# A change to a kernel

A Trainium2 kernel in Tile for eight cores. Each change is traced through the code before it is run; then its result is given, and at the end why.

## The inputs

From the reference program:

~~~python
kernel_name = 'mk_early_fusion_d1_tok_img1024_r4_a51727'
~~~

The reference program's inputs, by name, type and shape, before any split over the cores:

~~~text
x: bfloat16 [16, 3, 96, 96]
txt: bfloat16 [16, 77, 256]
L0_tok_W: bfloat16 [256, 768]
L0_tok_b: bfloat16 [256]
L0_tok_pos_embd: bfloat16 [1, 36, 256]
L0_attn_ln_gamma: bfloat16 [256]
L0_attn_ln_beta: bfloat16 [256]
L0_attn_W_in: bfloat16 [256, 1160]
L0_attn_b_in: bfloat16 [1160]
L0_attn_A_log: bfloat16 [8]
L0_attn_D_skip: bfloat16 [8]
L0_attn_dt_bias: bfloat16 [8]
L0_attn_W_out: bfloat16 [512, 256]
L0_attn_b_out: bfloat16 [256]
L0_ffn_Wr: bfloat16 [8, 256]
L0_ffn_br: bfloat16 [8]
L0_ffn_W1: bfloat16 [8, 1024, 256]
L0_ffn_b1: bfloat16 [8, 1024]
L0_ffn_W2: bfloat16 [8, 256, 1024]
L0_ffn_b2: bfloat16 [8, 256]
L0_ffn_gamma: bfloat16 [256]
L0_ffn_beta: bfloat16 [256]
~~~

## The kernel

This version passes the check below.

~~~python
from contextlib import ExitStack
from concourse import mybir
import concourse.bass as bass
F32 = mybir.dt.float32
BF = mybir.dt.bfloat16
AF = mybir.ActivationFunctionType
ALU = mybir.AluOpType
ALL8 = ("core_a", "core_b", "hbm")
GROUPS = [list(range(8))]
T = 113
NI = 36
NS = 2
D = 256
H = 8
E = 8
NC = 3
CI = 16
CAP = NC * CI
EPS = 1e-5
MARK = 1024.0
BACK = 2.0
FIRST = 2.0
STEP = 2
TUNE = {
    "xin": 0.03, "wtT": 0.71, "pos": -9.85, "txt": -1.16, "win": -0.89, "gb": -5.41, "small": 6.67, "wr": -16.04, "wout": -3.12,
    "w1T": -4.39, "brb": -6.3, "b1n": -3.63, "late": 10.99, "xrr0": -4.76, "xp0": -15.49, "xT0": -8.28, "xrr1": -13.62,
    "xp1": -2.97, "xT1": 4.14, "hps0": -4.88, "h0": -4.24, "hps1": -8.51, "h1": -15.73, "gbp": -11.08, "gbc": -0.34, "expA": -14.31,
    "dident": -2.54, "wst": 1.63, "wmv": -0.08, "wrc": -2.05, "wrp": -68.87, "wrT": 11.41, "b1p": 4.88, "b1c": 4.97, "link": 7.37,
    "l10st": -2.36, "l10mv": 36.66, "rr0l": 3.16, "rr0": 4.85, "xh0": 27.13, "ub1_0": 4.37, "ub0_0": 34, "uTa0": 0.22, "uTb0": 0.39,
    "dtp0": 347.7, "da10": -9.64, "da20": -8.61, "da30": -11.88, "dt0": -15.11, "dA0": -18.41, "Rt0_0": 19.42, "Rt2_0": -8.18,
    "Rt4_0": 0.86, "Rt6_0": -0.72, "bc0": 26.97, "bcs0": -39.05, "gp0": -2.41, "gm0": -1.3, "xsp0": 15.45, "xs0": 7.37,
    "dtx0_0": 4.54, "dtx4_0": 29.24, "z0_0": 12.76, "z1_0": 5.68, "z2_0": 17.32, "z3_0": 3.33, "ez10": 17.74, "ez20": 27.25,
    "ez30": -3.84, "sz0": -5.92, "dp0_0": 9.39, "E0_0": 4.92, "M0_0": 0.55, "dp1_0": 13.25, "E1_0": 44.1, "M1_0": 3.01,
    "r10l": 0.76, "r10": 14, "s1a0": 5.27, "s1b0": 4.99, "hp0": -1.96, "y0_0": 2.19, "y1_0": 5.49, "op00": 2.58, "gt0_0": 14.14,
    "op10": 3.38, "gt1_0": 2.81, "op20": -1.28, "h20": 11.44, "l20st": 9.73, "l20mv": 3.16, "h2T0": -3.6, "tT0": 1.8, "r20l": 7.43,
    "r20": 1.75, "lg0": 8.32, "lgs0": 2.08, "m80": -0.79, "m8p0": -1.99, "rep0": 10.19, "sel0": 2.03, "cp0": 3.76, "tgb0": 1.95,
    "P0_0": 10.65, "xcp00_0": 7.83, "xc00_0": -1.58, "xcp01_0": 0.4, "xc01_0": 8.45, "P1_0": 15.67, "xcp10_0": -27.68,
    "xc10_0": -35.74, "xcp11_0": -2.57, "xc11_0": -56.08, "xg0s": -5.32, "xg0": 3.79, "ov0": -46.15, "nv0": -8.87, "ex0": -3.74,
    "ex20": -3.49, "sm0": -8.67, "exb0": -4.61, "Pw0_0": -11.9, "Pw1_0": 5.17, "Pw2_0": -3.43, "h2b0": -3.34, "PTp0": 3.49,
    "PT0,GT0": 7.31, "l11st": 1.2, "l11mv": 2.46, "rr1l": 5.55, "rr1": 4.07, "xh1": -1.88, "ub1_1": -0.81, "ub0_1": 4.68,
    "uTa1": -0.61, "uTb1": 0.21, "dtp1": -1.29, "da11": -9.87, "da21": -0.91, "da31": -1.41, "dt1": -0.37, "dA1": 1.65,
    "Rt0_1": -97.23, "Rt2_1": -93.83, "Rt4_1": -3.72, "Rt6_1": 2.49, "bc1": -53.57, "bcs1": -3.52, "gp1": -8.31, "gm1": -11.77,
    "xsp1": -93.16, "xs1": 3.56, "dtx0_1": -71.47, "dtx4_1": -6.77, "z0_1": 4.32, "z1_1": 1, "z2_1": 0.73, "z3_1": -0.82,
    "ez11": -1.75, "ez21": 0.57, "ez31": 10.1, "sz1": -5.6, "dp0_1": -122.38, "E0_1": -19.59, "M0_1": -20.84, "dp1_1": -0.91,
    "E1_1": 1.71, "M1_1": -59.33, "r11l": -1.21, "r11": -2.46, "s1a1": 3.8, "s1b1": 11.56, "hp1": -0.87, "y0_1": 6.18,
    "y1_1": -19.06, "op01": -176.36, "gt0_1": 7.36, "op11": -5.87, "gt1_1": -1.31, "op21": -1.21, "h21": -0.93, "l21st": -10.01,
    "l21mv": -8.75, "h2T1": -1.55, "tT1": 4.77, "r21l": -5.79, "r21": -7.87, "lg1": -4.72, "lgs1": -6.39, "m81": -0.91,
    "m8p1": -6.01, "rep1": -5.46, "sel1": -6.91, "cp1": -15.06, "tgb1": -0.83, "P0_1": 0.1, "xcp00_1": -18.23, "xc00_1": -0.79,
    "xcp01_1": 0.14, "xc01_1": -3.48, "P1_1": -32.09, "xcp10_1": -38.53, "xc10_1": -0.92, "xcp11_1": -25.64, "xc11_1": 1.74,
    "xg1s": 1.1, "xg1": -1.11, "ov1": -0.38, "nv1": -18.96, "ex1": 0.14, "ex21": -6.81, "exb1": -11.19, "Pw0_1": -1.99,
    "Pw1_1": -14.46, "Pw2_1": -1.03, "h2b1": -1.71, "PTp1": -197.81, "PT1,GT1": -15.5, "cnt": -9.89, "cnts": -1.09,
    "tgb0,tgb1": -5.66, "hp0_0,ffn": -2.42, "hT0_0": -18.95, "hp1_0,ffn": -5.12, "hT1_0": -5.07, "hp2_0,ffn": -4.69, "hT2_0": -0.55,
    "hp3_0,ffn": 0.68, "hT3_0": 0.92, "hp4_0,ffn": 5.13, "hT4_0": 0.68, "hp5_0,ffn": -1.33, "hT5_0": -5.96, "hp6_0,ffn": -7.97,
    "hT6_0": -3.01, "hp7_0,ffn": -8.47, "hT7_0": -10.96, "oc0_0_0,ffn00": -22.36, "oc1_0_0,ffn01": -2.08, "oc2_0_0,ffn02": -5.41,
    "oc0_2_0,ffn00": -10.15, "oc1_2_0,ffn01": -6.29, "oc2_2_0,ffn02": -0.04, "oc0_4_0,ffn00": -6.15, "oc1_4_0,ffn01": -9.65,
    "oc2_4_0,ffn02": -3.41, "oc0_6_0,ffn00": -16.24, "oc1_6_0,ffn01": -18.94, "oc2_6_0,ffn02": -11.36, "oca0_0": -15.6,
    "oca1_0": -6.72, "oca2_0": -4.92, "og0s": -6.29, "og0": -6.24, "hp0_1,ffn": -52.24, "hT0_1": -10.4, "hp1_1,ffn": -10.86,
    "hT1_1": -8.65, "hT2_1": -4.71, "hp3_1,ffn": -3.4, "hT3_1": 4.07, "hp4_1,ffn": -1.47, "hT4_1": -3.31, "hp5_1,ffn": -9.38,
    "hT5_1": -7.87, "hp6_1,ffn": -11.22, "hT6_1": -3.06, "hp7_1,ffn": -5.63, "hT7_1": -1.03, "oc0_0_1,ffn10": -6.76,
    "oc1_0_1,ffn11": -75.32, "oc2_0_1,ffn12": -69.52, "oc0_2_1,ffn10": -30.98, "oc1_2_1,ffn11": -7.6, "oc2_2_1,ffn12": 5.57,
    "oc0_4_1,ffn10": 24.14, "oc1_4_1,ffn11": -0.54, "oc2_4_1,ffn12": -6.95, "oc0_6_1,ffn10": 3.06, "oc1_6_1,ffn11": 0.95,
    "oc2_6_1,ffn12": 3.01, "oca0_1": -5.93, "oca1_1": 1.69, "oca2_1": 7.72, "og1s": -0.12, "og1": 7.03, "yc00": -161.84,
    "yc0": 4.82, "l30st": -0.04, "l30mv": -25.02, "r30l": -11.85, "r30": -18.18, "q20": -3.93, "fin0": -17.34, "fg0s": -11.61,
    "fg0": -5.6, "-": -9.63, "yc01": -4.21, "yc1": -14, "l31st": -9.09, "l31mv": 1.48, "r31l": -8.68, "r31": -0.55, "q21": 1.96,
    "fin1": -0.55, "fg1s": -8.45, "fg1": -1.62, "-": 0.02,
}
class Plan:
    BANKS = 7
    SLACK = 0.1
    def __init__(self):
        self.ops, self.last_w, self.readers, self.users = [], {}, {}, {}
    def __call__(self, eng, dur, fn, r=(), w=(), bank=(), bonus=0.0):
        n = len(self.ops)
        deps = set()
        for t in r:
            deps.add(self.last_w[t])
        for t in w:
            if t in self.last_w:
                deps.add(self.last_w[t])
            deps.update(self.readers.get(t, ()))
        for t in r:
            self.readers.setdefault(t, set()).add(n)
        for t in w:
            self.last_w[t] = n
            self.readers[t] = set()
        for b in bank:
            self.users.setdefault(b, []).append(n)
        deps.discard(n)
        alts = dict(eng) if isinstance(eng, dict) else {eng: dur}
        self.ops.append(dict(alts=alts, many=isinstance(eng, dict), fn=fn, deps=deps, bank=tuple(bank), bonus=bonus, name=",".join(w)))
        return n
    @staticmethod
    def hop(a, b):
        if a == "PE" and b == "PE":
            return 0.0
        if a in ("DMA", "NET"):
            return 0.03
        return 0.2 if a == "PE" else 0.18 if b == "PE" else 0.135
    def order(self):
        ops = self.ops
        succ = [[] for _ in ops]
        for n, o in enumerate(ops):
            for d in o["deps"]:
                succ[d].append(n)
        level = [0.0] * len(ops)
        for n in reversed(range(len(ops))):
            o = ops[n]
            e, d = min(o["alts"].items(), key=lambda a: a[1])
            level[n] = d + max([level[m] + self.hop(e, next(iter(ops[m]["alts"]))) for m in succ[n]], default=0.0)
        rank = [level[n] + ops[n]["bonus"] + TUNE.get(ops[n]["name"], 0.0) for n in range(len(ops))]
        start, end, eng = {}, {}, {}
        free = {}
        left = {b: len(u) for b, u in self.users.items()}
        slot, slots = {}, [(0.0, i) for i in range(self.BANKS)]
        todo = set(range(len(ops)))
        while todo:
            best = None
            cand = {}
            for n in todo:
                o = ops[n]
                if any(d not in end for d in o["deps"]):
                    continue
                new = [b for b in o["bank"] if b not in slot]
                if len(slots) < len(new):
                    continue
                choice = None
                for e, dur in o["alts"].items():
                    t = max([end[d] + self.hop(eng[d], e) for d in o["deps"]], default=0.0)
                    if new:
                        t = max(t, sorted(slots)[len(new) - 1][0] + 0.1)
                    if e == "ALL":
                        t = max([t] + list(free.values()))
                    elif e not in ("DMA", "NET"):
                        t = max(t, free.get(e, 0.0))
                    if choice is None or t + dur < choice[0] - 0.02:
                        choice = (t + dur, t, e)
                cand.setdefault(choice[2], []).append((choice[1], n, choice[0]))
            for e, cs in cand.items():
                pick = None
                for t, n, done in sorted(cs, key=lambda c: -rank[c[1]]):
                    if pick is None or done <= pick[0] + self.SLACK:
                        pick = (t, n, e, done)
                if best is None or pick < best:
                    best = pick
            t, n, e, done = best
            o = ops[n]
            todo.remove(n)
            start[n], end[n], eng[n] = t, done, e
            for x in free if e == "ALL" else (e,):
                free[x] = done
            for b in o["bank"]:
                if b not in slot:
                    slots.sort()
                    slot[b] = slots.pop(0)[1]
                left[b] -= 1
                if left[b] == 0:
                    slots.append((max(end[u] for u in self.users[b]), slot[b]))
        self.start, self.end, self.slot, self.eng = start, end, slot, eng
        return sorted(range(len(ops)), key=lambda n: (start[n], n))
def input_shard_spec():
    return {
        "x": (ALL8, None, None, None),
        "txt": (ALL8, None, None),
    }
def kernel(tc, ins, outs):
    nc = tc.nc
    ET = mybir.EngineType
    with tc.sbuf_pool(name="sb", bufs=1) as sb, tc.psum_pool(name="ps", bufs=1) as ps:
        xg = [sb.tile([128, E, 2, CAP], BF, name=f"xg{b}") for b in range(NS)]
        og = [sb.tile([128, NC, D], BF, name=f"og{b}") for b in range(NS)]
        fg = [sb.tile([T, 8, D], BF, name=f"fg{b}") for b in range(NS)]
        with tc.manual_schedule(engines={ET.PE, ET.Activation, ET.DVE, ET.Pool, ET.SP}):
            with ExitStack() as stack:
                _body(tc, nc, ins, outs[0], sb, ps, stack, xg, og, fg)
def _body(tc, nc, ins, out, sb, ps, stack, xg, og, fg):
    V, S, G, PE = nc.vector, nc.scalar, nc.gpsimd, nc.tensor
    identb = sb.tile([128, 128], BF, name="identb")
    V.memset(identb[:], 0.0)
    ones = sb.tile([128, 128], BF, name="ones")
    V.memset(ones[:], 1.0)
    G.affine_select(out=identb[:], in_=identb[:], compare_op=ALU.not_equal, fill=1.0, base=0,
                    pattern=[[-1, 128]], channel_multiplier=1)
    xin = sb.tile([36, 16 * 96], BF, name="xin")
    nc.sync.dma_start(out=xin[:], in_=ins["x"].rearrange("b c (hp i) w -> (b c hp) (i w)", i=16))
    wtT = sb.tile([128, 6, D], BF, name="wtT")
    nc.sync.dma_start_transpose(out=wtT[:], in_=ins["L0_tok_W"][:, :])
    S.preload_act_table_set("natural_log_exp_and_others")
    base = sb.tile([T, NS, D], BF, name="base")
    G.dma_start(out=base[NI:T, :, :], in_=ins["txt"].rearrange("b t d -> t b d"))
    pos = sb.tile([NI, D], BF, name="pos")
    G.dma_start(out=pos[:], in_=ins["L0_tok_pos_embd"][0])
    tokb = sb.tile([NI, D], BF, name="tokb")
    G.dma_start(out=tokb[:], in_=ins["L0_tok_b"][None, :].to_broadcast([NI, D]))
    R_BIN, R_DTB, R_BOUT, R_GAM, R_BET, R_END = 0, 1160, 1168, 1424, 1680, 1936
    rows = sb.tile([128, R_END], BF, name="rows")
    V.memset(rows[:, 0:R_GAM], 0.0)
    def row(off, key, n):
        src = ins[key][None, :] if len(ins[key].shape) == 1 else ins[key][:, :]
        nc.sync.dma_start(out=rows[0:1, off:off + n], in_=src)
    def load(shape, name, src, trans=False):
        x = sb.tile(shape, BF, name=name)
        (nc.sync.dma_start_transpose if trans else nc.sync.dma_start)(out=x[:], in_=src)
        return x
    win = load([128, 2, 1160], "win", ins["L0_attn_W_in"].rearrange("(a p) k -> p a k", p=128))
    row(R_GAM, "L0_attn_ln_gamma", 256)
    row(R_BET, "L0_attn_ln_beta", 256)
    row(R_BIN, "L0_attn_b_in", 1160)
    row(R_DTB, "L0_attn_dt_bias", 8)
    alog = load([T, H], "alog", ins["L0_attn_A_log"][None, :].to_broadcast([T, H]))
    dsk = load([T, H], "dsk", ins["L0_attn_D_skip"][None, :].to_broadcast([T, H]))
    wr = load([E, D], "wr", ins["L0_ffn_Wr"][:, :])
    wout = load([128, 4, D], "wout", ins["L0_attn_W_out"].rearrange("(a p) k -> p a k", p=128))
    row(R_BOUT, "L0_attn_b_out", 256)
    mine = nc.sync.partition_id()
    w1T = load([128, 2, 1024], "w1T", ins["L0_ffn_W1"][bass.ds(mine, 1)].rearrange("o f d -> (o f) d"), trans=True)
    brb = load([T, E], "brb", ins["L0_ffn_br"][None, :].to_broadcast([T, E]))
    w2T = load([128, 8, D], "w2T", ins["L0_ffn_W2"][bass.ds(mine, 1)].rearrange("o d f -> (o d) f"), trans=True)
    b1n = load([8, 128], "b1n", ins["L0_ffn_b1"][bass.ds(mine, 1)].rearrange("o (a p) -> (o a) p", p=128))
    b2a = load([E, D], "b2a", ins["L0_ffn_b2"][:, :])
    gamf = load([T, D], "gamf", ins["L0_ffn_gamma"][None, :].to_broadcast([T, D]))
    betf = load([T, D], "betf", ins["L0_ffn_beta"][None, :].to_broadcast([T, D]))
    epsc = sb.tile([T, 1], F32, name="epsc")
    V.memset(epsc[:], EPS)
    epsq = sb.tile([T, 1], F32, name="epsq")
    V.memset(epsq[:], EPS * EPS)
    m8p = sb.tile([T, NS, 8], F32, name="m8p")
    V.memset(m8p[:], 3.0e38)
    trile = sb.tile([T, T + 1], BF, name="trile")
    G.affine_select(out=trile[:], in_=ones[:T, :T + 1], compare_op=ALU.is_ge, fill=0.0, base=0,
                    pattern=[[1, T + 1]], channel_multiplier=-1)
    trigt = sb.tile([T, T], BF, name="trigt")
    G.affine_select(out=trigt[:], in_=ones[:T, :T], compare_op=ALU.is_gt, fill=0.0, base=0,
                    pattern=[[-1, T]], channel_multiplier=1)
    rankm = sb.tile([T, T], BF, name="rankm")
    G.affine_select(out=rankm[:], in_=trile[:, :T], compare_op=ALU.not_equal, fill=MARK, base=0,
                    pattern=[[1, T]], channel_multiplier=-1)
    iot = sb.tile([T, CAP], F32, name="iot")
    G.iota(iot[:], pattern=[[1, CAP]], base=int(MARK), channel_multiplier=0, allow_small_or_imprecise_dtypes=True)
    identf = sb.tile([T, T], F32, name="identf")
    G.tensor_copy(out=identf[:], in_=identb[:T, :T])
    dident = sb.tile([T, H, T], BF, name="dident")
    expA = sb.tile([T, H], F32, name="expA")
    dummy = ps.tile([128, 512], F32, name="warm", tag="warm")
    onef = sb.tile([T, 1], F32, name="onef")
    V.memset(onef[:], 1.0)
    over = sb.tile([T, NS], F32, name="over")
    op = Plan()
    B, shapes = {}, {}
    def bank(name, shape, dt=F32):
        shapes[name] = (shape, dt)
        return name
    def pe(*ns):
        return sum(max(n * 0.00052, 0.026) for n in ns)
    for name, t in (("xin", 2.3), ("wtT", 4.03), ("pos", 4.3), ("txt", 4.1), ("win", 6.05), ("gb", 6.1), ("small", 6.4),
                    ("wr", 6.8), ("wout", 8.8), ("w1T", 11.8), ("brb", 11.9), ("w2T", 14.2), ("b1n", 14.4), ("late", 15.7)):
        op("DMA", t, None, w=(name,))
    def copy(e, out, in_):
        (S.copy if e == "ACT" else V.tensor_copy if e == "DVE" else G.tensor_copy)(out=out, in_=in_)
    ENG = {"DVE": V, "POOL": G}
    def sbt(shape, dt, name):
        return sb.tile(shape, dt, name=name)
    xrr = sbt([36, 2, 6, 128], BF, "xrr")
    xinv = xin[:].rearrange("q (ih i w j) -> q ih w i j", ih=2, w=6, j=16)
    xT = sbt([128, 2, 6, T + 1], BF, "xT")
    V.memset(xT[:, :, :, NI:], 0.0)
    for ih in range(2):
        xpb = bank(f"xp{ih}", [128, 6, 36], BF)
        def f(ih=ih):
            V.tensor_copy(out=xrr[:, ih].rearrange("q w (i j) -> q w i j", j=16), in_=xinv[:, ih])
        op("DVE", 0.27, f, r=("xin",), w=(f"xrr{ih}",))
        def f(ih=ih, xpb=xpb):
            for w in range(6):
                PE.transpose(B[xpb][:, w, :], xrr[:, ih, w], identb[:36, :36])
        op("PE", 0.18, f, r=(f"xrr{ih}",), w=(f"xp{ih}",), bank=(xpb,))
        def f(ih=ih, xpb=xpb):
            (V.tensor_copy if ih == 0 else S.copy)(out=xT[:, ih, :, 0:NI].rearrange("p g (hp w) -> p g hp w", w=6),
                                                   in_=B[xpb][:].rearrange("p w (g hp) -> p g hp w", hp=6))
        op("DVE" if ih == 0 else "ACT", 0.29 if ih == 0 else 0.23, f, r=(f"xp{ih}",), w=(f"xT{ih}",), bank=(xpb,))
    def f():
        V.tensor_tensor(out=base[0:NI], in0=pos[:].unsqueeze(1).to_broadcast([NI, NS, D]),
                        in1=tokb[:].unsqueeze(1).to_broadcast([NI, NS, D]), op=ALU.add)
    op("DVE", 0.34, f, r=("pos",), w=("base",))
    for b in range(NS):
        hb = bank(f"h{b}", [T, D])
        def f(b=b, hb=hb):
            for kk in range(6):
                PE.matmul(B[hb][:], lhsT=xT[:, kk % 2, b * 3 + kk // 2, 0:T], rhs=wtT[:, kk], start=(kk == 0), stop=False)
        op("PE", 0.65 if b else 1.19, f, r=("xT0", "xT1", "wtT"), w=(f"hps{b}",), bank=(hb,))
        def f(b=b, hb=hb):
            PE.matmul(B[hb][:], lhsT=identb[:T, :T], rhs=base[:, b], start=False, stop=True)
        op("PE", 0.11, f, r=("base", "txt", f"hps{b}"), w=(f"h{b}",), bank=(hb,))
    gbc = sbt([128, 4], F32, "gbc")
    gbb = bank("gbp", [128, 4])
    def f():
        for i, off in enumerate((R_GAM, R_GAM + 128, R_BET, R_BET + 128)):
            PE.matmul(B[gbb][:, i:i + 1], lhsT=rows[0:1, off:off + 128], rhs=ones[0:1, 0:1], start=True, stop=True)
    op("PE", 0.15, f, r=("gb",), w=("gbp",), bank=(gbb,))
    op("ACT", 0.06, lambda: S.copy(out=gbc[:], in_=B[gbb][:]), r=("gbp",), w=("gbc",), bank=(gbb,))
    b1c = sbt([128, 8], F32, "b1c")
    wrT = sbt([128, 2, 8], F32, "wrT")
    op("ACT", 0.1, lambda: S.activation(out=expA[:], in_=alog[:], func=AF.Exp), r=("small",), w=("expA",))
    op("POOL", 1.65, lambda: G.tensor_tensor(out=dident[:], in0=identb[:T, :T].unsqueeze(1).to_broadcast([T, H, T]),
                                             in1=dsk[:].unsqueeze(2).to_broadcast([T, H, T]), op=ALU.mult),
       r=("small",), w=("dident",))
    wst = sbt([E, 6], F32, "wst")
    wmv = sbt([E, 2], F32, "wmv")
    wrc = sbt([E, D], F32, "wrc")
    op("DVE", 0.335, lambda: V.bn_stats(out=wst[:], in_=wr[:]), r=("wr",), w=("wst",))
    op("DVE", 0.075, lambda: V.bn_aggr(out=wmv[:], in_=wst[:]), r=("wst",), w=("wmv",))
    op("DVE", 0.27, lambda: V.tensor_scalar(out=wrc[:], in0=wr[:], scalar1=wmv[:, 0:1], scalar2=None, op0=ALU.subtract),
       r=("wmv",), w=("wrc",))
    wrb = bank("wrp", [128, 2, 8])
    def f():
        for k in range(2):
            PE.transpose(B[wrb][:, k, :], wrc[:, k * 128:(k + 1) * 128], identf[:8, :8])
    op("PE", 0.2, f, r=("wrc",), w=("wrp",), bank=(wrb,))
    op("DVE", 0.08, lambda: V.tensor_copy(out=wrT[:], in_=B[wrb][:]), r=("wrp",), w=("wrT",), bank=(wrb,))
    b1b = bank("b1p", [128, 8], BF)
    op("PE", 0.05, lambda: PE.transpose(B[b1b][:], b1n[:], identb[:8, :8]), r=("b1n",), w=("b1p",), bank=(b1b,))
    op("DVE", 0.075, lambda: V.tensor_copy(out=b1c[:], in_=B[b1b][:]), r=("b1p",), w=("b1c",), bank=(b1b,))
    def stats(eng_src, src, nm, r, bank=()):
        st = sbt([T, 6], F32, nm + "st")
        mv = sbt([T, 2], F32, nm + "mv")
        op("DVE", 0.335, lambda: V.bn_stats(out=st[:], in_=src()), r=r, w=(nm + "st",), bank=bank)
        op("DVE", 0.075, lambda: V.bn_aggr(out=mv[:], in_=st[:]), r=(nm + "st",), w=(nm + "mv",))
        return mv
    def rsqrt(mv, mvt, nm, scale=1.0, bias=None):
        o = sbt([T, 1], F32, nm)
        op("ACT", 0.19, lambda: S.activation(out=o[:], in_=mv[:, 1:2], func=AF.Ln, scale=scale, bias=(bias or epsc)[:]),
           r=(mvt,), w=(nm + "l",))
        op("ACT", 0.095, lambda: S.activation(out=o[:], in_=o[:], func=AF.Exp, scale=-0.5), r=(nm + "l",), w=(nm,))
        return o
    link = []
    def f():
        link.append(stack.enter_context(tc.collective(replica_groups=GROUPS, shared_outs=[t[:] for t in xg + og + fg], sems=6)))
    op("POOL", 0.2, f, r=("w1T", "w2T"), w=("link",))
    def send(i, dst, src, r, w, lat, **pattern):
        def f():
            cc = link[0]
            inc = cc.remote_dma_broadcast_einops(dst, src, remote_sem=cc.sems[i], **pattern)
            cc.wait_inc(cc.sems[i], inc, acquire=[dst])
        op("POOL", 0.1, f, r=r + ("link",), w=(w + "s",))
        op("NET", lat, None, r=(w + "s",), w=(w,))
    def mixer(b):
        n = lambda x: f"{x}{b}"
        hb = n("h")
        mv = stats(None, lambda: B[hb][:], n("l1"), (n("h"),), (hb,))
        rr = rsqrt(mv, n("l1") + "mv", n("rr"), scale=1.0 + EPS, bias=epsq)
        xh = sbt([T, D], BF, n("xh"))
        op("DVE", 0.45, lambda: V.tensor_scalar(out=xh[:], in0=B[hb][:], scalar1=mv[:, 0:1], scalar2=rr[:], op0=ALU.subtract, op1=ALU.mult),
           r=(n("h"), n("rr")), w=(n("xh"),), bank=(hb,))
        uT = sbt([128, 2, T + 1], BF, n("uT"))
        ub = [bank(n(f"ub{k}_"), [128, T + 1], BF) for k in range(2)]
        for k in (1, 0):
            op("PE", pe(113), lambda k=k: PE.transpose(B[ub[k]][:, 0:T], xh[:, k * 128:(k + 1) * 128], identb[:T, :T]),
               r=(n("xh"),), w=(n(f"ub{k}_"),), bank=(ub[k],))
        op("DVE", 0.245, lambda: V.tensor_scalar(out=uT[:, 0, 0:T], in0=B[ub[0]][:, 0:T], scalar1=gbc[:, 0:1], scalar2=gbc[:, 2:3], op0=ALU.mult, op1=ALU.add),
           r=(n("ub0_"), "gbc"), w=(n("uTa"),), bank=(ub[0],))
        op("ACT", 0.33, lambda: S.activation(out=uT[:, 1, 0:T], in_=B[ub[1]][:, 0:T], func=AF.Identity, scale=gbc[:, 1:2], bias=gbc[:, 3:4]),
           r=(n("ub1_"), "gbc"), w=(n("uTb"),), bank=(ub[1],))
        U = (n("uTa"), n("uTb"), "win", "small")
        db = bank(n("dtp"), [T, H])
        def f():
            PE.matmul(B[db][:], lhsT=ones[:, :T], rhs=rows[:, R_DTB:R_DTB + 8], start=True, stop=False)
            PE.matmul(B[db][:], lhsT=ones[:, :T], rhs=rows[:, R_BIN + 1152:R_BIN + 1160], start=False, stop=False)
            for k in range(2):
                PE.matmul(B[db][:], lhsT=uT[:, k, 0:T], rhs=win[:, k, 1152:1160], start=False, stop=(k == 1))
        op("PE", 0.15, f, r=U, w=(n("dtp"),), bank=(db,))
        da = sbt([T, H], F32, n("dta"))
        dt = sbt([T, H], F32, n("dt"))
        dA = sbt([T, H], F32, n("dA"))
        op("ACT", 0.06, lambda: S.activation(out=da[:], in_=B[db][:], func=AF.Abs), r=(n("dtp"),), w=(n("da1"),), bank=(db,))
        op("ACT", 0.1, lambda: S.activation(out=da[:], in_=da[:], func=AF.Exp, scale=-1.0), r=(n("da1"),), w=(n("da2"),))
        op("ACT", 0.1, lambda: S.activation(out=da[:], in_=da[:], func=AF.Ln, bias=1.0), r=(n("da2"),), w=(n("da3"),))
        op("DVE", 0.08, lambda: V.scalar_tensor_tensor(out=dt[:], in0=B[db][:], scalar=0.0, in1=da[:], op0=ALU.max, op1=ALU.add),
           r=(n("da3"),), w=(n("dt"),), bank=(db,))
        op("DVE", 0.08, lambda: V.scalar_tensor_tensor(out=dA[:], in0=dt[:], scalar=-1.0, in1=expA[:], op0=ALU.mult, op1=ALU.mult),
           r=(n("dt"), "expA"), w=(n("dA"),))
        Rt = sbt([T, H, T + 1], BF, n("Rt"))
        for a in range(0, H, 2):
            op({"DVE": 0.31, "POOL": 0.48}, 0, lambda e, a=a: ENG[e].tensor_tensor(
                out=Rt[:, a:a + 2, :], in0=trile[:].unsqueeze(1).to_broadcast([T, 2, T + 1]),
                in1=dA[:, a:a + 2].unsqueeze(2).to_broadcast([T, 2, T + 1]), op=ALU.mult),
               r=(n("dA"),), w=(n(f"Rt{a}_"),))
        bb = bank(n("bc"), [64, 2, T + 1])
        def f():
            for i in range(2):
                c0 = 1024 + 64 * i
                for k in range(2):
                    PE.matmul(B[bb][:, i, 0:T], lhsT=win[:, k, c0:c0 + 64], rhs=uT[:, k, 0:T], start=(k == 0), stop=False)
                PE.matmul(B[bb][:, i, 0:T], lhsT=rows[:, R_BIN + c0:R_BIN + c0 + 64], rhs=ones[:, :T], start=False, stop=True)
        op("PE", 0.45, f, r=U, w=(n("bc"),), bank=(bb,))
        bcs = sbt([64, 2, T + 1], BF, n("bcs"))
        op({"DVE": 0.3, "ACT": 0.33}, 0, lambda e: copy(e, bcs[:, :, 0:T], B[bb][:, :, 0:T]), r=(n("bc"),), w=(n("bcs"),), bank=(bb,))
        gb_ = bank(n("gp"), [T, T])
        op("PE", pe(113), lambda: PE.matmul(B[gb_][:], lhsT=bcs[:, 0, 0:T], rhs=bcs[:, 1, 0:T], start=True, stop=True),
           r=(n("bcs"),), w=(n("gp"),), bank=(gb_,))
        gm = sbt([T, T + 1], BF, n("gm"))
        V.memset(gm[:, T:T + 1], 0.0)
        op("DVE", 0.23, lambda: V.tensor_tensor(out=gm[:, 0:T], in0=B[gb_][:], in1=trile[:, 0:T], op=ALU.mult), r=(n("gp"),), w=(n("gm"),), bank=(gb_,))
        xb = bank(n("xsp"), [T, 512])
        def f():
            PE.matmul(B[xb][:], lhsT=ones[:, :T], rhs=rows[:, R_BIN + 512:R_BIN + 1024], start=True, stop=False)
            for k in range(2):
                PE.matmul(B[xb][:], lhsT=uT[:, k, 0:T], rhs=win[:, k, 512:1024], start=False, stop=(k == 1))
        op("PE", pe(512, 512, 512), f, r=U, w=(n("xsp"),), bank=(xb,))
        xs = sbt([T, 512], BF, n("xs"))
        op({"ACT": 0.48, "DVE": 0.6}, 0, lambda e: copy(e, xs[:], B[xb][:]), r=(n("xsp"),), w=(n("xs"),), bank=(xb,))
        dtx = sbt([T, 512], BF, n("dtx"))
        for a in range(0, H, 4):
            op({"POOL": 0.51, "DVE": 0.34}, 0, lambda e, a=a: ENG[e].tensor_tensor(
                out=dtx[:, 64 * a:64 * a + 256].rearrange("t (h p) -> t h p", h=4), in0=xs[:, 64 * a:64 * a + 256].rearrange("t (h p) -> t h p", h=4),
                in1=dt[:, a:a + 4].unsqueeze(2).to_broadcast([T, 4, 64]), op=ALU.mult),
               r=(n("xs"), n("dt")), w=(n(f"dtx{a}_"),))
        zb = bank(n("zp"), [128, 4, T])
        for c in range(4):
            def f(c=c):
                c0 = c * 128
                for k in range(2):
                    PE.matmul(B[zb][:, c], lhsT=win[:, k, c0:c0 + 128], rhs=uT[:, k, 0:T], start=(k == 0), stop=False)
                PE.matmul(B[zb][:, c], lhsT=rows[:, R_BIN + c0:R_BIN + c0 + 128], rhs=ones[:, :T], start=False, stop=True)
            op("PE", pe(113, 113, 113), f, r=U, w=(n(f"z{c}_"),), bank=(zb,))
        ez = sbt([128, 4, T], F32, n("ez"))
        sz = sbt([128, 4, T], BF, n("sz"))
        Z = tuple(n(f"z{c}_") for c in range(4))
        op("ACT", 0.43, lambda: S.activation(out=ez[:], in_=B[zb][:], func=AF.Exp, scale=-1.0), r=Z, w=(n("ez1"),), bank=(zb,))
        op("ACT", 0.47, lambda: S.activation(out=ez[:], in_=ez[:], func=AF.Ln, bias=1.0), r=(n("ez1"),), w=(n("ez2"),))
        op("ACT", 0.47, lambda: S.activation(out=ez[:], in_=ez[:], func=AF.Exp, scale=-1.0), r=(n("ez2"),), w=(n("ez3"),))
        op("DVE", 0.54, lambda: V.tensor_tensor(out=sz[:], in0=B[zb][:], in1=ez[:], op=ALU.mult), r=(n("ez3"),), w=(n("sz"),), bank=(zb,))
        M = sbt([T, H, T + 1], BF, n("M"))
        for q in range(2):
            qb = bank(n(f"dp{q}_"), [T, 4, T + 1])
            h4 = slice(4 * q, 4 * q + 4)
            op("PE", pe(456), lambda qb=qb, h4=h4: PE.matmul(B[qb][:], lhsT=trigt[:], rhs=Rt[:, h4, :], start=True, stop=True),
               r=(n(f"Rt{4 * q}_"), n(f"Rt{4 * q + 2}_")), w=(n(f"dp{q}_"),), bank=(qb,))
            op("ACT", 0.43, lambda qb=qb, h4=h4: S.activation(out=M[:, h4, :], in_=B[qb][:], func=AF.Exp),
               r=(n(f"dp{q}_"),), w=(n(f"E{q}_"),), bank=(qb,))
            op({"DVE": 0.31, "POOL": 1.0}, 0, lambda e, h4=h4: ENG[e].tensor_tensor(
                out=M[:, h4, :], in0=M[:, h4, :], in1=gm[:].unsqueeze(1).to_broadcast([T, 4, T + 1]), op=ALU.mult),
               r=(n(f"E{q}_"), n("gm")), w=(n(f"M{q}_"),))
        r1 = rsqrt(mv, n("l1") + "mv", n("r1"))
        s1 = sbt([T, 2], F32, n("s1"))
        hp = sbt([T, D], F32, n("hp"))
        op("POOL", 0.18, lambda: G.tensor_scalar(out=s1[:, 0:1], in0=r1[:], scalar1=1.0, scalar2=None, op0=ALU.add), r=(n("r1"),), w=(n("s1a"),))
        op("POOL", 0.24, lambda: G.tensor_scalar(out=s1[:, 1:2], in0=r1[:], scalar1=mv[:, 0:1], scalar2=-1.0, op0=ALU.mult, op1=ALU.mult),
           r=(n("r1"),), w=(n("s1b"),))
        op("ACT", 0.45, lambda: S.activation(out=hp[:], in_=B[hb][:], func=AF.Identity, scale=s1[:, 0:1], bias=s1[:, 1:2]),
           r=(n("s1a"), n("s1b")), w=(n("hp"),), bank=(hb,))
        yb = [bank(n(f"yp{q}_"), [128, 2, T]) for q in range(2)]
        for q in range(2):
            def f(q=q):
                for hh in range(4 * q, 4 * q + 4):
                    o = B[yb[q]][64 * (hh % 2):64 * (hh % 2) + 64, hh // 2 - 2 * q, :]
                    PE.matmul(o, lhsT=xs[:, 64 * hh:64 * hh + 64], rhs=dident[:, hh, :], start=True, stop=False)
                    PE.matmul(o, lhsT=dtx[:, 64 * hh:64 * hh + 64], rhs=M[:, hh, 0:T], start=False, stop=True)
            op("PE", pe(*[113] * 8), f, r=(n("xs"), "dident", n(f"dtx{4 * q}_"), n(f"M{q}_")), w=(n(f"y{q}_"),), bank=(yb[q],))
        gt = sbt([128, 4, T], BF, n("gt"))
        ob = bank(n("op"), [T, D])
        def f():
            PE.matmul(B[ob][:], lhsT=identf[:], rhs=hp[:], start=True, stop=False)
            PE.matmul(B[ob][:], lhsT=ones[:, :T], rhs=rows[:, R_BOUT:R_BOUT + D], start=False, stop=False)
        op("PE", 0.71, f, r=(n("hp"), "wout"), w=(n("op0"),), bank=(ob,))
        for q in range(2):
            c2 = slice(2 * q, 2 * q + 2)
            op("DVE", 0.3, lambda q=q, c2=c2: V.tensor_tensor(out=gt[:, c2], in0=B[yb[q]][:], in1=sz[:, c2], op=ALU.mult),
               r=(n("sz"), n(f"y{q}_")), w=(n(f"gt{q}_"),), bank=(yb[q],))
            def f(q=q):
                for c in range(2 * q, 2 * q + 2):
                    PE.matmul(B[ob][:], lhsT=gt[:, c, :], rhs=wout[:, c, :], start=False, stop=(c == 3))
            op("PE", pe(256, 256), f, r=(n(f"gt{q}_"), n(f"op{q}"), "wout"), w=(n(f"op{q + 1}"),), bank=(ob,))
        h2 = sbt([T, D], F32, n("h2"))
        op({"ACT": 0.265, "DVE": 0.33}, 0, lambda e: copy(e, h2[:], B[ob][:]), r=(n("op2"),), w=(n("h2"),), bank=(ob,))
        mv2 = stats(None, lambda: h2[:], n("l2"), (n("h2"),))
        hb2 = bank(n("h2T"), [128, 2, T])
        def f():
            for k in range(2):
                PE.transpose(B[hb2][:, k], h2[:, k * 128:(k + 1) * 128], identf[:])
        op("PE", 0.24, f, r=(n("h2"),), w=(n("h2T"),), bank=(hb2,))
        tT = sbt([128, 2, T], F32, n("tT"))
        op({"ACT": 0.24, "DVE": 0.3}, 0, lambda e: copy(e, tT[:], B[hb2][:]), r=(n("h2T"),), w=(n("tT"),), bank=(hb2,))
        r2 = rsqrt(mv2, n("l2") + "mv", n("r2"))
        lb = bank(n("lg"), [T, 8])
        def f():
            for k in range(2):
                PE.matmul(B[lb][:], lhsT=tT[:, k], rhs=wrT[:, k], start=(k == 0), stop=(k == 1))
        op("PE", 0.53, f, r=(n("tT"), "wrT"), w=(n("lg"),), bank=(lb,))
        lgs = sbt([T, 8], F32, n("lgs"))
        m8 = sbt([T, 8], F32, n("m8"))
        rep = sbt([T, 8], F32, n("rep"))
        sel = sbt([T, 8], BF, n("sel"))
        tgb = sbt([T, D], BF, n("tgb"))
        op("DVE", 0.14, lambda: V.scalar_tensor_tensor(out=lgs[:], in0=B[lb][:], scalar=r2[:], in1=brb[:], op0=ALU.mult, op1=ALU.add),
           r=(n("lg"), n("r2"), "brb"), w=(n("lgs"),), bank=(lb,))
        op("DVE", 0.08, lambda: V.max(out=m8[:], in_=lgs[:]), r=(n("lgs"),), w=(n("m8"),))
        op("DVE", 0.07, lambda: V.tensor_copy(out=m8p[:, b, 0:2], in_=m8[:, 0:2]), r=(n("m8"),), w=(n("m8p"),))
        op("DVE", 0.08, lambda: V.match_replace(out=rep[:], in_to_replace=m8p[:, b, :], in_values=lgs[:], imm_value=-3.0e38), r=(n("m8p"),), w=(n("rep"),))
        op("DVE", 0.08, lambda: V.tensor_tensor(out=sel[:], in0=rep[:], in1=lgs[:], op=ALU.not_equal), r=(n("rep"),), w=(n("sel"),))
        cb = bank(n("cp"), [T, 8])
        op("PE", 0.1, lambda: PE.matmul(B[cb][:], lhsT=rankm[:], rhs=sel[:], start=True, stop=True), r=(n("sel"),), w=(n("cp"),), bank=(cb,))
        op("DVE", 0.325, lambda: V.tensor_scalar(out=tgb[:], in0=h2[:], scalar1=mv2[:, 0:1], scalar2=r2[:], op0=ALU.subtract, op1=ALU.mult),
           r=(n("h2"), n("r2")), w=(n("tgb"),), bonus=-1.8)
        P = sbt([T, E, CAP], BF, n("P"))
        xc = sbt([128, E, 2, CAP], BF, n("xc"))
        for q in range(2):
            e = slice(4 * q, 4 * q + 4)
            op("DVE", 0.27, lambda e=e: V.tensor_tensor(out=P[:, e], in0=iot[:].unsqueeze(1).to_broadcast([T, 4, CAP]),
                                                         in1=B[cb][:, e].unsqueeze(2).to_broadcast([T, 4, CAP]), op=ALU.is_equal),
               r=(n("cp"),), w=(n(f"P{q}_"),), bank=(cb,))
            for k in range(2):
                db2 = bank(n(f"xcp{q}{k}_"), [128, 4, CAP])
                op("PE", pe(192), lambda k=k, e=e, db2=db2: PE.matmul(B[db2][:], lhsT=tgb[:, k * 128:(k + 1) * 128], rhs=P[:, e], start=True, stop=True),
                   r=(n("tgb"), n(f"P{q}_")), w=(n(f"xcp{q}{k}_"),), bank=(db2,))
                op({"DVE": 0.27, "ACT": 0.22}, 0, lambda en, k=k, e=e, db2=db2: copy(en, xc[:, e, k], B[db2][:]),
                   r=(n(f"xcp{q}{k}_"),), w=(n(f"xc{q}{k}_"),), bank=(db2,))
        send(b, xg[b][:].rearrange("p e k j -> p e (k j)"), xc[:].rearrange("p e k j -> p e (k j)"),
             tuple(n(f"xc{q}{k}_") for q in range(2) for k in range(2)), n("xg"), 1.2, rearrange="R P S F -> S P R F")
        ov = sbt([T, 8], F32, n("ov"))
        op("DVE", 0.14, lambda: V.scalar_tensor_tensor(out=ov[:], in0=B[cb][:], scalar=MARK + CAP, in1=sel[:], op0=ALU.is_ge, op1=ALU.mult,
                                                       accum_out=over[:, b:b + 1]), r=(n("cp"), n("sel")), w=(n("ov"),), bank=(cb,), bonus=-6.0)
        nv = sbt([T, 1], F32, n("nv"))
        ex = sbt([T, 8], F32, n("ex"))
        sm = sbt([T, 1], F32, n("sm"))
        exb = sbt([T, 8], BF, n("exb"))
        Pw = sbt([T, NC, E, CI], BF, n("Pw"))
        op("POOL", 0.18, lambda: G.tensor_scalar(out=nv[:], in0=m8[:, 0:1], scalar1=-1.0, scalar2=None, op0=ALU.mult), r=(n("m8"),), w=(n("nv"),))
        op("ACT", 0.19, lambda: S.activation(out=ex[:], in_=lgs[:], func=AF.Exp, bias=nv[:]), r=(n("lgs"), n("nv")), w=(n("ex"),))
        op("DVE", 0.08, lambda: V.scalar_tensor_tensor(out=ex[:], in0=ex[:], scalar=1.0, in1=sel[:], op0=ALU.mult, op1=ALU.mult, accum_out=sm[:]),
           r=(n("ex"), n("sel")), w=(n("ex2"),))
        op("DVE", 0.08, lambda: V.reciprocal(out=sm[:], in_=sm[:]), r=(n("ex2"),), w=(n("sm"),))
        op("DVE", 0.13, lambda: V.tensor_scalar(out=exb[:], in0=ex[:], scalar1=sm[:], scalar2=None, op0=ALU.mult), r=(n("sm"),), w=(n("exb"),))
        for c in range(NC):
            op("POOL", 0.355, lambda c=c: G.tensor_tensor(out=Pw[:, c], in0=P[:, :, c * CI:(c + 1) * CI],
                                                         in1=exb[:].unsqueeze(2).to_broadcast([T, E, CI]), op=ALU.mult),
               r=(n("exb"), n("P0_"), n("P1_")), w=(n(f"Pw{c}_"),))
        h2b = sbt([T, D], F32, n("h2b"))
        op({"POOL": 0.63, "DVE": 0.33}, 0, lambda e: ENG[e].tensor_tensor(out=h2b[:], in0=h2[:], in1=betf[:], op=ALU.add), r=(n("h2"), "late"), w=(n("h2b"),), bonus=-8.0)
        PT = sbt([128, NC + 1, T + 1], BF, n("PT"))
        tb = bank(n("PTp"), [128, NC + 1, T + 1], BF)
        def f():
            for c in range(NC):
                PE.transpose(B[tb][:, c, 0:T], Pw[:, c].rearrange("t e i -> t (e i)"), identb[:T, :T])
            PE.transpose(B[tb][0:8, NC, 0:T], exb[:], identb[:T, :T])
        op("PE", 0.35, f, r=tuple(n(f"Pw{c}_") for c in range(NC)), w=(n("PTp"),), bank=(tb,))
        def f(e):
            copy(e, PT[:, 0:NC, 0:T], B[tb][:, 0:NC, 0:T])
            copy(e, PT[0:8, NC, 0:T], B[tb][0:8, NC, 0:T])
        op({"ACT": 0.49, "DVE": 0.37}, 0, f, r=(n("PTp"),), w=(n("PT"), n("GT")), bank=(tb,))
        return PT, tgb, h2b, exb, ov
    def check_over():
        cnt = sbt([1, 1], F32, "cnt")
        cb = bank("cnt", [1, 1])
        def f():
            for b in range(NS):
                PE.matmul(B[cb][:], lhsT=over[:, b:b + 1], rhs=onef[:], start=(b == 0), stop=(b == NS - 1))
        op("PE", 0.1, f, r=("ov0", "ov1"), w=("cnt",), bank=(cb,), bonus=-4.0)
        op("DVE", 0.07, lambda: V.tensor_copy(out=cnt[:], in_=B[cb][:]), r=("cnt",), w=("cnts",), bank=(cb,), bonus=-4.0)
        def f():
            n = nc.values_load(cnt[:].bitcast(mybir.dt.int32), min_val=0, max_val=0x7f000000,
                               skip_runtime_bounds_check_because="only compared with 0")
            with tc.If(n > 0):
                spill()
        op("ALL", 0.42, f, r=("cnts", "exb0", "exb1", "tgb0", "tgb1"), w=("tgb0", "tgb1"))
    def spill():
        acc = dummy
        tT = sbt([128, 2, NS, T], BF, "o_tT")
        wov = sbt([T, NS, 8], F32, "o_w")
        b1 = sbt([1, 128], BF, "o_b1")
        b1t = sbt([128, 1], F32, "o_b1t")
        sums = sbt([T, NS, D], F32, "o_sum")
        w1 = sbt([128, D], BF, "o_w1")
        w2 = sbt([128, 2, 128], BF, "o_w2")
        wT = sbt([128, 512], BF, "o_wT")
        hid = sbt([128, NS, T], BF, "o_hid")
        for b in range(NS):
            V.tensor_tensor(out=wov[:, b], in0=mix[b][3][:], in1=mix[b][4][:], op=ALU.mult)
            for k in range(2):
                PE.matmul(acc[:, k * T:(k + 1) * T], lhsT=mix[b][1][:, k * 128:(k + 1) * 128], rhs=identb[:T, :T], start=True, stop=True)
            V.tensor_copy(out=tT[:, :, b], in_=acc[:, 0:2 * T].rearrange("p (k t) -> p k t", k=2))
        V.memset(sums[:], 0.0)
        w1d = ins["L0_ffn_W1"].rearrange("e (a p) d -> e a p d", p=128)
        w2d = ins["L0_ffn_W2"].rearrange("e (k p) (a f) -> e a p k f", p=128, f=128)
        b1d = ins["L0_ffn_b1"].rearrange("e (a p) -> e a p", p=128)
        with tc.For_i(0, E) as e:
            with tc.For_i(0, 8) as f:
                at = (bass.ds(e, 1), bass.ds(f, 1))
                nc.sync.dma_start(out=w1[:], in_=w1d[at].rearrange("e a p d -> (e a p) d"))
                nc.sync.dma_start(out=w2[:], in_=w2d[at].rearrange("e a p k f -> (e a p) k f"))
                nc.sync.dma_start(out=b1[:], in_=b1d[at].rearrange("e a p -> (e a) p"))
                for k in range(2):
                    PE.matmul(acc[:, k * 128:(k + 1) * 128], lhsT=w1[:, k * 128:(k + 1) * 128], rhs=identb[:], start=True, stop=True)
                    PE.matmul(acc[:, 256 + k * 128:384 + k * 128], lhsT=w2[:, k], rhs=identb[:], start=True, stop=True)
                V.tensor_copy(out=wT[:], in_=acc[:])
                PE.matmul(acc[:, 0:1], lhsT=b1[:], rhs=ones[0:1, 0:1], start=True, stop=True)
                V.tensor_copy(out=b1t[:], in_=acc[:, 0:1])
                for k in range(2):
                    PE.matmul(acc[:, 0:NS * T], lhsT=wT[:, k * 128:(k + 1) * 128], rhs=tT[:, k].rearrange("p b t -> p (b t)"),
                              start=(k == 0), stop=(k == 1))
                V.tensor_scalar(out=hid[:].rearrange("p b t -> p (b t)"), in0=acc[:, 0:NS * T], scalar1=b1t[:],
                                scalar2=0.0, op0=ALU.add, op1=ALU.max)
                for b in range(NS):
                    PE.matmul(acc[0:T, 0:D], lhsT=hid[:, b], rhs=wT[:, 256:512], start=True, stop=True)
                    V.scalar_tensor_tensor(out=sums[:, b], in0=acc[0:T, 0:D], scalar=wov[:, b, at[0]], in1=sums[:, b], op0=ALU.mult, op1=ALU.add)
        for b in range(NS):
            V.tensor_tensor(out=mix[b][1][:], in0=mix[b][1][:], in1=sums[:, b], op=ALU.add)
    def expert(b):
        n = lambda x: f"{x}{b}"
        hT = sbt([128, 8, NC, 128], BF, n("hT"))
        xv = xg[b][:].rearrange("p r k (c i) -> p k c r i", c=NC)
        for fi in range(8):
            hbk = bank(n(f"hp{fi}_"), [128, NC, E, CI])
            def f(fi=fi, hbk=hbk):
                for k in range(2):
                    PE.matmul(B[hbk][:], lhsT=w1T[:, k, fi * 128:(fi + 1) * 128], rhs=xv[:, k], start=(k == 0), stop=(k == 1))
            op("PE", pe(384, 384), f, r=(n("xg"), "w1T"), w=(n(f"hp{fi}_"), "ffn"), bank=(hbk,))
            def f(e, fi=fi, hbk=hbk):
                hv = B[hbk][:].rearrange("p c r i -> p (c r i)")
                ho = hT[:, fi].rearrange("p c s -> p (c s)")
                if e == "DVE":
                    V.tensor_scalar(out=ho, in0=hv, scalar1=b1c[:, fi:fi + 1], scalar2=0.0, op0=ALU.add, op1=ALU.max)
                else:
                    S.activation(out=ho, in_=hv, func=AF.Relu, bias=b1c[:, fi:fi + 1])
            op({"ACT": 0.465, "DVE": 0.525}, 0, f, r=(n(f"hp{fi}_"), "b1c"), w=(n(f"hT{fi}_"),), bank=(hbk,))
        oc = sbt([128, NC, D], BF, n("oc"))
        obk = [bank(n(f"oc{c}_"), [128, D]) for c in range(NC)]
        for g in range(0, 8, STEP):
            for c in range(NC):
                def f(c=c, g=g):
                    for fi in range(g, g + STEP):
                        PE.matmul(B[obk[c]][:], lhsT=hT[:, fi, c], rhs=w2T[:, fi], start=(fi == 0), stop=(fi == 7))
                op("PE", pe(*[256] * STEP), f, r=tuple(n(f"hT{fi}_") for fi in range(g, g + STEP)) + ("w2T",) + ((n(f"oc{c}_{g - STEP}_"),) if g else ()),
                   w=(n(f"oc{c}_{g}_"), n("ffn") + str(c)), bank=(obk[c],))
        for c in range(NC):
            op({"ACT": 0.27, "DVE": 0.33}, 0, lambda e, c=c: copy(e, oc[:, c], B[obk[c]][:]), r=(n(f"oc{c}_{8 - STEP}_"),), w=(n(f"oca{c}_"),), bank=(obk[c],))
        send(2 + b, og[b][:], oc[:], tuple(n(f"oca{c}_") for c in range(NC)), n("og"), 1.2,
             rearrange="R (S i) c d -> S (R i) c d")
    def combine(b, PT, tgb, h2b, *_):
        n = lambda x: f"{x}{b}"
        yb = bank(n("yc"), [T, D])
        def f():
            PE.matmul(B[yb][:], lhsT=identb[:T, :T], rhs=tgb[:], start=True, stop=False)
            PE.matmul(B[yb][:], lhsT=PT[0:8, NC, 0:T], rhs=b2a[:], start=False, stop=False)
        op("PE", pe(256, 256), f, r=(n("tgb"), n("GT"), "late"), w=(n("yc0"),), bank=(yb,), bonus=-8.0)
        def f():
            for c in range(NC):
                PE.matmul(B[yb][:], lhsT=PT[:, c, 0:T], rhs=og[b][:, c], start=False, stop=(c == NC - 1))
        op("PE", pe(256, 256, 256), f, r=(n("PT"), n("og"), n("yc0")), w=(n("yc"),), bank=(yb,))
        mv = stats(None, lambda: B[yb][:], n("l3"), (n("yc"),), (yb,))
        r3 = rsqrt(mv, n("l3") + "mv", n("r3"))
        q2 = sbt([T, D], F32, n("q2"))
        fin = sbt([T, D], BF, n("fin"))
        op("DVE", 0.4, lambda: V.scalar_tensor_tensor(out=q2[:], in0=B[yb][:], scalar=mv[:, 0:1], in1=gamf[:], op0=ALU.subtract, op1=ALU.mult),
           r=(n("l3") + "mv", "late"), w=(n("q2"),), bank=(yb,))
        op("DVE", 0.4, lambda: V.scalar_tensor_tensor(out=fin[:], in0=q2[:], scalar=r3[:], in1=h2b[:], op0=ALU.mult, op1=ALU.add),
           r=(n("q2"), n("r3"), n("h2b")), w=(n("fin"),))
        send(4 + b, fg[b][:], fin[:], (n("fin"),), n("fg"), 2.2, repeat="R p f -> S p R f")
        op("SP", 0.4, lambda: nc.sync.dma_start(out=out.rearrange("(r b) t d -> b t r d", r=8)[b], in_=fg[b][:]), r=(n("fg"),))
    first = len(op.ops)
    mix = []
    mix.append(mixer(0))
    for o in op.ops[first:]:
        o["bonus"] += FIRST
    mix.append(mixer(1))
    check_over()
    first = len(op.ops)
    expert(0)
    for o in op.ops[first:]:
        o["bonus"] -= BACK
    expert(1)
    combine(0, *mix[0])
    combine(1, *mix[1])
    last = 0.55
    for i in op.order():
        o = op.ops[i]
        if o["fn"] is None:
            continue
        if op.eng[i] == "PE":
            gap = op.start[i] - last
            fill = int(gap / 0.107) if op.start[i] < 5.3 else int((gap - 0.1) * 0.75 / 0.066)
            for _ in range(max(fill, 0)):
                PE.matmul(dummy[:, 0:128], lhsT=ones[:], rhs=ones[:], start=True, stop=True)
            last = op.end[i]
        for name in o["bank"]:
            if name not in B:
                shape, dt = shapes[name]
                B[name] = ps.tile(shape, dt, name=name, tag=f"bank{op.slot[name]}")
        o["fn"](*([op.eng[i]] if o["many"] else []))
~~~

## The check

Each version is built for the chip and then run in the instruction-level simulator with its race detector on. The run must end, and the outputs must be finite and agree with the reference within bounds. A version can fail by a data race, a semaphore race, a deadlock, NaN or inf, wrong values, a read of memory that it has not written, or a refusal by the build. The simulator fills memory that was never written with NaN and refuses most reads of bytes that still belong to an earlier tile. Tile gives a tile its slot at its first write; tiles of one tag take their slots in the order in which the code first writes them, while other ready work may be reordered; a deadlock over slots is found when the kernel is built.

## Change 1, to the kernel above

~~~diff
--- before.py
+++ after.py
@@ -1,6 +1,7 @@
 from contextlib import ExitStack
 from concourse import mybir
 import concourse.bass as bass
+from concourse.libnrt import ArmIdentity, PhysicalAddress, get_dma_mask_from_physical, logical_to_physical_core_id
 F32 = mybir.dt.float32
 BF = mybir.dt.bfloat16
 AF = mybir.ActivationFunctionType
@@ -64,6 +65,9 @@
     "fg0": -5.6, "-": -9.63, "yc01": -4.21, "yc1": -14, "l31st": -9.09, "l31mv": 1.48, "r31l": -8.68, "r31": -0.55, "q21": 1.96,
     "fin1": -0.55, "fg1s": -8.45, "fg1": -1.62, "-": 0.02,
 }
+def route(arm):
+    to = PhysicalAddress.from_phys(logical_to_physical_core_id(arm.logical - arm.logical % 8, arm.node_id_4), node_id=arm.node_id_4)
+    return to, get_dma_mask_from_physical(int(arm) % 128, to.phys)
 class Plan:
     BANKS = 7
     SLACK = 0.1
@@ -341,6 +345,15 @@
             cc.wait_inc(cc.sems[i], inc, acquire=[dst])
         op("POOL", 0.1, f, r=r + ("link",), w=(w + "s",))
         op("NET", lat, None, r=(w + "s",), w=(w,))
+    def home(cc, sem, dst, src):
+        arms = [ArmIdentity(k, n=128) for k in range(128)]
+        total = sum(bin(route(a)[1]).count("1") for a in arms if a.logical < 8)
+        for arm in tc.SwitchCoreId([mybir.EngineType.Pool], n=128):
+            rank = arm.logical % 8
+            to, mask = route(arm)
+            cc.remote_dma(dst[:, rank], src[:], remote_sem=sem, pid=to.pnc, routing_id=to.rid, dma_engine_mask=mask)
+            if rank == 0:
+                cc.wait_inc(sem, total, acquire=[dst[:]])
     def mixer(b):
         n = lambda x: f"{x}{b}"
         hb = n("h")
@@ -652,7 +665,8 @@
            r=(n("l3") + "mv", "late"), w=(n("q2"),), bank=(yb,))
         op("DVE", 0.4, lambda: V.scalar_tensor_tensor(out=fin[:], in0=q2[:], scalar=r3[:], in1=h2b[:], op0=ALU.mult, op1=ALU.add),
            r=(n("q2"), n("r3"), n("h2b")), w=(n("fin"),))
-        send(4 + b, fg[b][:], fin[:], (n("fin"),), n("fg"), 2.2, repeat="R p f -> S p R f")
+        op("POOL", 0.2, lambda: home(link[0], link[0].sems[4 + b], fg[b], fin), r=(n("fin"), "link"), w=(n("fgs"),))
+        op("NET", 1.2, None, r=(n("fgs"),), w=(n("fg"),))
         op("SP", 0.4, lambda: nc.sync.dma_start(out=out.rearrange("(r b) t d -> b t r d", r=8)[b], in_=fg[b][:]), r=(n("fg"),))
     first = len(op.ops)
     mix = []
~~~

### Trace

1. Hunks in order.
- The import adds `ArmIdentity`, `PhysicalAddress`, `get_dma_mask_from_physical` and `logical_to_physical_core_id`.
- `route(arm)` is host arithmetic. It returns an address and a DMA engine mask for the logical core `arm.logical - arm.logical % 8`.
- `home(cc, sem, dst, src)` is a Pool helper. It touches `dst[:, rank]` on a remote core, `src` locally, and one semaphore.
- In `combine`, `send(4 + b, fg[b][:], fin[:], ...)` is replaced by a POOL op that calls `home` on `sems[4 + b]`, and by a NET op of 1.2 instead of 2.2. The SP store of `fg[b]` is untouched.

2. Do the new names and operands have the right shapes? `fg` is `sb.tile([T, 8, D], BF)`, so `dst[:, rank]` is `[113, 256]` bf16. `fin` is `sbt([T, D], BF)`, also `[113, 256]` bf16. Both tiles are in SBUF, partitions come from dim 0, and each row is 512 contiguous bytes. `fin` is written by the `scalar_tensor_tensor` whose `w` is `fin{b}`, and the new op reads `r=(n("fin"), "link")`. `link[0]` is appended by the "link" op, and that dependency is kept. The operands fit.

3. Where does each rank write? For the arm with `arm.logical` 0, `rank = 0` and the target is logical 0, column 0. For `arm.logical` 3, `rank = 3` and the target is `3 - 3 = 0`, column 3. For `arm.logical` 7, the target is 0, column 7. If the cores are one group of eight, all eight writes land on the rank-0 core in disjoint 512-byte columns of `fg[b]`. The store uses `out.rearrange("(r b) t d -> b t r d", r=8)[b]`, so column r becomes row block r, as it did with the old pattern "R p f -> S p R f". Placement on rank 0 is right.

4. Can the wait on rank 0 pass early or never? `total = sum(bin(route(a)[1]).count("1") for a in arms if a.logical < 8)` adds the engine counts of eight masks, one for each sender to rank 0, the rank-0 self-copy included. The Trainium skill's DMA page says that each participating engine's last descriptor posts a strongly ordered +1 after that engine's data, so a sum over engines is a completion count if a masked remote DMA posts one increment for each engine in the mask. It also says that an HWDGE sequencer writes the remaining 16 − k. Which of the two `remote_dma` does with `dma_engine_mask` is not printed, and neither is the body of `ArmIdentity`. What is printed is that sender and waiter use the same `route`, so the two sides agree on the mask. No fault is shown here.

5. Is one semaphore used by two transfers? b = 0 uses `sems[4]` and b = 1 uses `sems[5]`, while `sems=6` gives indices 0 to 5. Earlier sends use 0 and 1 for `xg`, and 2 and 3 for `og`. Every contributor to `sems[4]` on rank 0 is counted in one full total, so no subset can satisfy it. Ranks 1 to 7 receive no increments on these two and wait on none.

6. Could Pool block in a cycle? Rank 0 waits inside `home` for `fin{b}` of all ranks. Another rank's `fin0` needs `og0`, which needs rank 0's `send(2, ...)`. That send is before rank 0's own `home` for b = 0, because its `fin0` depends on `yc0`, which reads `og0`. For b = 1 the same chain goes through `og1`. If the order puts `home` for b = 0 ahead of the `og1` send, every rank issues its b = 0 transfer before any wait, and ranks 1 to 7 do not wait at all. So rank 0 is released. No cycle appears.

7. Does the shorter NET time disturb PSUM slots? `order()` may shift ranks and starts, but `slot` is freed at the maximum end of the users, and emission follows `sorted(..., key=(start, n))`. The dependencies still hold every consumer after its producer, so only timing moves.

8. What do ranks 1 to 7 hold in `fg[b]` at the store? Before the change, `repeat="R p f -> S p R f"` carried each rank's `fin` to every S, and the wait in `send` ran on every core. Now the single write is `cc.remote_dma(dst[:, rank], src[:], ...)`, addressed to the rank-0 core only. The wait is under `if rank == 0:`.

Take rank 3. Its Pool issues one copy of `fin` to column 3 of the rank-0 core's `fg[0]` and leaves the switch. It has no local write to its own `fg[0]`. A search of the rest finds `fg`, apart from its being passed to `_body`, in three places: the tile creation, `shared_outs`, and `combine`. No memset or copy fills it. For rank 7 the result is the same, and for b = 1 likewise.

9. Is the store limited to rank 0? The line is `op("SP", 0.4, lambda: nc.sync.dma_start(out=out.rearrange(...)[b], in_=fg[b][:]), r=(n("fg"),))`, outside any switch. All eight cores run it. On ranks 1 to 7 it reads 113 partitions × 8 × 256 bf16 that nobody has written on that core. The simulator fills such bytes with NaN, so those cores' `out` becomes NaN in all 16 row blocks. On rank 0 it follows the acquire of `dst[:]` and copies good data.

10. Would that be looked at? The kernel gives an `input_shard_spec` but no output spec, and the passing version completed `out` on every core. A check that takes only the first core's output and never inspects the other stores would accept the change. The printed lines do not say which is done, and the statement requires the outputs to be finite.

11. Weighing. The transfer to rank 0 is sound as far as printed: shapes, columns, semaphore index and Pool order agree, leaving the increment count per masked engine as a lesser unknown. The certain fact is that seven of eight cores store a never-written `fg[b]`. The read itself is filled rather than rejected, so the expected first symptom is NaN in an output. An unwritten-read report is the close alternative, and a pass is possible only if rank 0's output alone counts. The forecast is a failure by NaN.

Verdict before the run: it produces NaN or inf (chance of passing: 36 in 100).

### Result

The version read memory that it had not written, or went out of bounds.

~~~text
concourse.bass_interp.WorkerFailure: Worker process crashed during simulation: 2 (exit code 1), 3 (exit code 1), 4 (exit code 1), 5 (exit code 1), 6 (exit code 1), 7 (exit code 1), 8 (exit code 1)
Worker 2 raised RuntimeError: Attempt to read data for sbuf tensor fg0_104 (id: 10) accessed memory that's uninitialized
(The other workers' errors are in this exception's `raised`, and on stderr.)
~~~

## Trying a fix

Steps 8 and 9 found this fault: workers 2 to 8, likely ranks 1 to 7, run the unguarded SP store. Worker 2's message names fg0_104, the tile `fg[0]`, as uninitialized. Only rank 0 receives data, so the store of each b has to be limited to that rank.

~~~diff
--- before.py
+++ after.py
@@ -668,5 +668,9 @@
         op("POOL", 0.2, lambda: home(link[0], link[0].sems[4 + b], fg[b], fin), r=(n("fin"), "link"), w=(n("fgs"),))
         op("NET", 1.2, None, r=(n("fgs"),), w=(n("fg"),))
-        op("SP", 0.4, lambda: nc.sync.dma_start(out=out.rearrange("(r b) t d -> b t r d", r=8)[b], in_=fg[b][:]), r=(n("fg"),))
+        def store():
+            for arm in tc.SwitchCoreId([mybir.EngineType.SP], n=128):
+                if arm.logical % 8 == 0:
+                    nc.sync.dma_start(out=out.rearrange("(r b) t d -> b t r d", r=8)[b], in_=fg[b][:])
+        op("SP", 0.4, store, r=(n("fg"),))
     first = len(op.ops)
     mix = []
~~~

Ranks 1 to 7 no longer read `fg[b]`, for either b. On rank 0 the store still waits for the announced total after the Pool switch joins. No tile or semaphore index is added. The risks are a switch on SP with empty arms, a wrong engine count that the first fault hid, and a check that inspects `out` on the other seven cores. A pass is more likely than not. Chance of passing: 66 in 100.

The patched version passed the check.

The run confirms that the guarded store ends the refused read and that the engine count and empty SP arms pass; it was not run on a chip. The patch cures the fault for the check and keeps the gather to rank 0. It gives up the store to `out` on ranks 1 to 7. "has to be limited to that rank" is too strong: writing `fg[b]` on the other ranks before the store would also avoid an unwritten read.

## Why change 1 failed

The deciding rule, no read of unwritten memory, comes from the message and the stated check. Before the change, the `repeat=` push filled all of `fg[b]` on every core ahead of the store. With `home`, the join pads ranks 1 to 7 up to rank 0's count, so their store goes ahead without data. A chip (not run) would, by the code, store leftover bytes on those cores and leave rank 0's result untouched.

On a chip. Only the checker objects to this; by the code and the pages no harm to the result on a chip follows (not run).

The trace in hindsight. The fault was found in steps 8 and 9, but the predicted symptom was NaN; the read was refused. Step 9, "`out` becomes NaN", and step 11, "filled rather than rejected", are false. Step 6, "Rank 0 waits inside `home`", is false: `cc.wait_inc` only declares a count and holds no engine. Step 8, "The wait in `send` ran on every core", is false in the same way: each core announced the count, and its later store of `fg[b]` waited for it. Step 5, "wait on none" (repeated in step 6 as "do not wait at all"), is false: the join pads ranks 1 to 7 to rank 0's total, and the store after it waits for that. The absence of a cycle stands. Step 4 left the increments per mask open, and step 10 the cores judged; the patched version passes with `out` stored on rank 0 alone, which settles both for the simulator only. Recounted: 512 bytes per column and seven cores hold.

To carry over. When a push is narrowed to fewer receiving cores, check every later read of the destination that still runs on a core that no longer receives, and find who writes it there.
